# Grouped nine-tap convolution followed by three per-sample attention-weighted channel mixes

A Trainium2 kernel in raw Bass, and a series of changes to it. Each change is traced through the code, then its result is given.

A prologue turns the condition vectors into softmax weights over eight kernels, builds per-sample mixing matrices in three SBUF tables, and computes one bias vector per sample. The main loop walks 32 groups of four samples. For each group the tensor engine runs the convolution into `conv_ps`, composes three mixing matrices into one through `pair_ps` and `comp_ps`, and applies it in `mix`, with the operands of the convolution and of `mix` split into high and low float32r parts. Scalar and vector engines evacuate PSUM, make most of the splits and add the bias in `finish`, the pool engine prepares matrices, and the sync queue loads, rearranges and stores by DMA. Semaphore counts order everything: two-deep buffers are indexed by group parity, and the last two groups are written out with their own banks and waits.

## The inputs

The reference program's inputs, by name, type and shape:

~~~text
x: float32 [128, 64, 1024]
cond_128: float32 [128, 128]
fside_S_0: float32 [64]
L0_cond_weight: float32 [64, 16, 9]
L0_cond_c_weight: float32 [64, 128]
L1_cond_W0: float32 [128, 128]
L1_cond_b0: float32 [128]
L1_cond_W1: float32 [128, 128]
L1_cond_b1: float32 [128]
L1_cond_W2: float32 [128, 8]
L1_cond_b2: float32 [8]
L1_cond_weight: float32 [8, 64, 64, 1]
L1_cond_bias_k: float32 [8, 64]
L2_cond_W0: float32 [128, 128]
L2_cond_b0: float32 [128]
L2_cond_W1: float32 [128, 128]
L2_cond_b1: float32 [128]
L2_cond_W2: float32 [128, 8]
L2_cond_b2: float32 [8]
L2_cond_weight: float32 [8, 64, 64, 1]
L2_cond_bias_k: float32 [8, 64]
L3_cond_W0: float32 [128, 128]
L3_cond_b0: float32 [128]
L3_cond_W1: float32 [128, 128]
L3_cond_b1: float32 [128]
L3_cond_W2: float32 [128, 8]
L3_cond_b2: float32 [8]
L3_cond_weight: float32 [8, 64, 64, 1]
L3_cond_bias_k: float32 [8, 64]
~~~

## The kernel

This version passes the check below.

~~~python
from contextlib import ExitStack
import numpy as np
import concourse.bass as bass
from concourse import mybir
F32 = mybir.dt.float32
F32R = mybir.dt.float32r
ALU = mybir.AluOpType
ACT = mybir.ActivationFunctionType
AX_X = mybir.AxisListType.X
B, C, L = 128, 64, 1024
G, CG = 4, 16
TAPS, PAD = 9, 4
PH = 8
J = L // PH
QP = PH // 2
JX = J + 1
S = 4
NQ = B // S
PR = S // 2
D = 128
K = 8
KR = K + 1
PARTS = 3
NL = 3
N = S * J
NH = C // 2
NG = 4
TG = NH // NG
NTAB = NL * TG
BIAS_TURNS = (6, 13)
BIAS_PRODUCTS = (2, 9, 15)
CONV_AFTER = {5: (0, 0), 6: (0, 1), 7: (0, 2), 8: (0, 3), 11: (1, 0), 12: (1, 1), 14: (1, 2), 15: (1, 3), 19: (2, 0), 21: (2, 1)}
SPLIT_AT = {2: 1, 11: 2, 18: 3}
POOL_LOW = (1, 2)
ACT_ALONE = (0, 1)
DVE_ALONE = (2, 3)
YHIGH_AT = 17
YLOW_AT = 19
RS = 4
CH = 4
CW = NH * 2 * C // CH
NET = dict(cond=B, w0=NL * D, b01=2 * NL, cw=C, fcol=1, w1=NL * D, w2=NL * K)
FIRST = NET["cond"] + NET["w0"] + NET["b01"]
KEPT = dict(ident=128, parity=2)
ROW = dict(frow=C, b2=NL * K)
TOEP = dict(toep=2 * G * 128, eye_tap=2 * 128)
def columns(tile, widths):
    out, at = {}, 0
    for name, n in widths.items():
        out[name] = tile[:, at:at + n]
        at += n
    return out
def cond_resid_kernel(nc, x_h, net_h, kept_h, row_h, toep_h, mixrow_h, mats_h, out_h):
    with ExitStack() as ctx:
        def sb(name, shape, dt=F32):
            return ctx.enter_context(nc.sbuf_tensor(name, shape, dt))
        def sem(name):
            return ctx.enter_context(nc.semaphore(name))
        bank = [ctx.enter_context(nc.psum_tensor(f"bank{i}", [128, 512], F32)) for i in range(8)]
        conv_ps, mix_ps = bank[0:4], bank[4:6]
        pair_ps, comp_ps = bank[6], bank[7]
        def mix_bank(q, s):
            if isinstance(q, int) and q == NQ - 2:
                return conv_ps[s]
            if isinstance(q, int) and q == NQ - 1:
                return (mix_ps[0], mix_ps[1], pair_ps, comp_ps)[s]
            return mix_ps[s % 2]
        def result(q, par, s):
            if isinstance(q, int) and q == NQ - 1:
                return x_sb[:, 0].rearrange("p g s j -> p (g s j)")[:, s * QP * J:(s + 1) * QP * J]
            return out_sb[:, par, s, :]
        hid1_bank, hid2_bank = (bank[4], bank[6], bank[7]), bank[1:4]
        t_bank = (bank[4], bank[6], bank[7], bank[2], bank[3])
        TB = len(t_bank)
        table = [sb(f"table{n}", [128, B // 2, C]) for n in range(NL)]
        early = columns(table[2][:].rearrange("p b c -> p (b c)"), dict(net=sum(NET.values()), mixrow=NL * K * C))
        net = early["net"]
        mixrow = early["mixrow"][0:C + 1].rearrange("p (n m) -> p n m", n=NL)
        kept = sb("kept", [128, sum(KEPT.values())])
        row = sb("row", [1, sum(ROW.values())])
        part = columns(net, NET)
        cond, cw = part["cond"], part["cw"]
        ident, parity = columns(kept, KEPT).values()
        w0, w1, w2 = (part[n].rearrange("p (n m) -> p n m", n=NL) for n in ("w0", "w1", "w2"))
        b01 = part["b01"].rearrange("p (t n) -> p t n", t=2)
        fcol = part["fcol"][0:C, :]
        frow, b2 = columns(row, ROW).values()
        toep_hi = sb("toep_hi", [128, 2, G, 128], F32R)
        toep_lo = sb("toep_lo", [128, 2, G, 128], F32R)
        ybuf = sb("ybuf", [128, 2, 3, S * QP * J], F32R)
        mrow = ybuf[:, 1, 1:3].rearrange("p t f -> p (t f)")
        ones = sb("ones", [1, B])
        top = sb("top", [B, NL])
        expo = sb("expo", [B, NL, K])
        total = sb("total", [B, NL])
        recip = sb("recip", [B, NL])
        att = sb("att", [B, NL, K])
        mix_f = sb("mix_f", [128, S * G, 2, CG])
        att_pad = mix_f[:].rearrange("b a r o -> b (a r o)")[:, 0:NL * (128 + RS * KR)].bitcast(F32R)
        att_parts = att_pad.rearrange("b (n z) -> b n z", n=NL)[:, :, 0:RS * KR].rearrange(
            "b n (k t) -> b n k t", t=RS)
        att_t = sb("att_t", [128, NL, B], F32R)
        vrow = sb("vrow", [B, C])
        vcol = sb("vcol", [C + 1, B])
        vdup = sb("vdup", [B, G, 2, CG])
        beta = sb("beta", [128, B])
        x_sb = sb("x_sb", [128, 2, G, S, JX])
        x_hi = sb("x_hi", [128, 2, G, S, JX], F32R)
        x_lo = sb("x_lo", [128, 2, G, S, JX], F32R)
        conv_sb = sb("conv_sb", [128, 2, G, N])
        out_sb = sb("out_sb", [128, 2, S, QP * J])
        y_sb, y_hi, y_lo = (ybuf[:, :, t].rearrange("p r (h s j) -> p r h s j", h=QP, s=S) for t in range(3))
        y_sb = y_sb.bitcast(F32)
        mats = x_sb[:, 1].rearrange("p g s j -> p (g s j)")[:, 0:CW]
        mats_hi = conv_sb[:, 1].rearrange("p g n -> p (g n)")[:, 0:CW].bitcast(F32R)
        mats_lo = out_sb[:, 0].rearrange("p s n -> p (s n)")[:, 0:CW].bitcast(F32R)
        vadd = out_sb[:, 0].rearrange("p s n -> p (s n)")[:, CW:CW + C]
        second = columns(out_sb[:, 1].rearrange("p s n -> p (s n)"), dict(TOEP, hid1=NL * B, hid2=NL * B))
        toep, eye_tap = second["toep"], second["eye_tap"]
        toep_all = out_sb[:, 1].rearrange("p s n -> p (s n)")[:, 0:sum(TOEP.values())]
        hid1, hid2 = (second[n].rearrange("p (n b) -> p n b", n=NL) for n in ("hid1", "hid2"))
        a1_pair = sb("a1_pair", [128, 2, PR, C])
        a2_diag = sb("a2_diag", [128, 2, PR, 2 * C])
        a3_diag = sb("a3_diag", [128, 2, PR, 2 * C])
        a21_dup = sb("a21_dup", [128, 2, PR, 2, CG, G])
        mix_hi = sb("mix_hi", [128, 2, S, 128], F32R)
        mix_lo = sb("mix_lo", [128, 2, S, 128], F32R)
        net0_in, net_in, kept_in, toep_in, mats_in, mixrow_in, tab_in = (
            sem(n) for n in ("net0_in", "net_in", "kept_in", "toep_in", "mats_in", "mixrow_in", "tab_in"))
        mrow_zero = sem("mrow_zero")
        mats_hi_set, mats_lo_set, parts_zero, parts_set = (
            sem(n) for n in ("mats_hi_set", "mats_lo_set", "parts_zero", "parts_set"))
        x_in = [sem("x_in0"), sem("x_in1")]
        stored = [sem("stored0"), sem("stored1")]
        ones_set, toep_set, zeros_set = sem("ones_set"), sem("toep_set"), sem("zeros_set")
        hid1_ps, hid1_set, hid2_ps, hid2_set = sem("hid1_ps"), sem("hid1_set"), sem("hid2_ps"), sem("hid2_set")
        c0_ps, c0_set = sem("c0_ps"), sem("c0_set")
        logit_ps, centred, exp_set, att_set = sem("logit_ps"), sem("centred"), sem("exp_set"), sem("att_set")
        softmax_chain, bias_chain = sem("softmax_chain"), sem("bias_chain")
        att_t_ps, att_t_set = sem("att_t_ps"), sem("att_t_set")
        prod_ps, vrow_set, vcol_ps, vcol_set = sem("prod_ps"), sem("vrow_set"), sem("vcol_ps"), sem("vcol_set")
        tab_ps, tab_act, tab_dve = sem("tab_ps"), sem("tab_act"), sem("tab_dve")
        toep_hi_set, toep_lo_set = sem("toep_hi_set"), sem("toep_lo_set")
        xhi_set, xlo_set, conv_done, conv_out = (sem(n) for n in ("xhi_set", "xlo_set", "conv_done", "conv_out"))
        moved = [sem("moved0"), sem("moved1")]
        yhi_set, ylo_set, a3_in = sem("yhi_set"), sem("ylo_set"), sem("a3_in")
        yhi_first = sem("yhi_first")
        pair_in, a21_ps, a21_set, comp_done = sem("pair_in"), sem("a21_ps"), sem("a21_set"), sem("comp_done")
        mixf_set, mixhi_set, mixlo_set = sem("mixf_set"), sem("mixhi_set"), sem("mixlo_set")
        mix_done, out_act, out_dve = sem("mix_done"), sem("out_act"), sem("out_dve")
        def act_halves(t):
            return () if t in DVE_ALONE else (0, 1) if t in ACT_ALONE else (0,)
        def dve_halves(t):
            return () if t in ACT_ALONE else (0, 1) if t in DVE_ALONE else (1,)
        def act_banks(t):
            return sum(bool(act_halves(u)) for u in range(t))
        def dve_banks(t):
            return sum(bool(dve_halves(u)) for u in range(t))
        PEEL = 4
        def wait(eng, s, value):
            if not isinstance(value, int) or value > 0:
                eng.wait_ge(s, value)
        block = ctx.enter_context(nc.Block())
        @block.sync
        def _(sp):
            def load(q, par):
                sp.dma_start(x_sb[:, par].rearrange("p g s j -> p (g s j)"),
                             x_h[bass.ds(q * 128, 128), :]).then_inc(x_in[par], 16)
            def store(q, par):
                sp.wait_ge(out_dve, q + 1)
                sp.wait_ge(out_act, 3 * q + 3)
                sp.dma_start(out_h[bass.ds(q * 128, 128), :],
                             out_sb[:, par].rearrange("p s n -> p (s n)")).then_inc(stored[par], 16)
            def move(q, par, g):
                if g == 0:
                    wait(sp, ylo_set, q - 1)
                sp.wait_ge(conv_out, 4 * q + g + 1)
                sp.dma_start(y_sb[g::G, par].rearrange("p h s j -> p h (s j)"),
                             conv_sb[:, par, g, :]).then_inc(moved[par], 16)
            sp.dma_start(net[:, 0:FIRST], net_h[:, 0:FIRST]).then_inc(net0_in, 16)
            sp.dma_start(net[:, FIRST:], net_h[:, FIRST:]).then_inc(net_in, 16)
            sp.dma_start(row[:], row_h).then_inc(net_in, 16)
            sp.dma_start(mats, mats_h).then_inc(mats_in, 16)
            sp.dma_start(kept[:], kept_h).then_inc(kept_in, 16)
            sp.dma_start(toep_all, toep_h).then_inc(toep_in, 16)
            load(0, 0)
            sp.wait_ge(mrow_zero, 2)
            for i, (src, ready) in enumerate(((mats_hi, mats_hi_set), (mats_hi, mats_hi_set), (mats_lo, mats_lo_set))):
                sp.wait_ge(ready, 1)
                sp.dma_start(mrow[i::RS].rearrange("k (c n) -> k c n", c=CH).bitcast(F32),
                             src.bitcast(F32)).then_inc(tab_in, 16)
            sp.dma_start(mixrow, mixrow_h).then_inc(mixrow_in, 16)
            load(1, 1)
            sp.wait_ge(xhi_set, 1)
            sp.wait_ge(xlo_set, 1)
            load(2, 0)
            sp.wait_ge(tab_in, 16 * PARTS)
            for g in range(G):
                move(0, 0, g)
            def step(q, par):
                if not isinstance(q, int) or q + 2 < NQ:
                    sp.wait_ge(xhi_set, q + 1)
                    sp.wait_ge(xlo_set, q + 1)
                    load(q + 2, par)
                move(q, par, 0)
                if not isinstance(q, int) or q >= 3:
                    store(q - 3, 1 - par)
                for g in range(1, G):
                    move(q, par, g)
            for q in range(1, PEEL):
                step(q, q % 2)
            with sp.Fori(PEEL // 2, NQ // 2 - 1) as it:
                step(2 * it, 0)
                step(2 * it + 1, 1)
            step(NQ - 2, 0)
            step(NQ - 1, 1)
            store(NQ - 3, 1)
            def store_part(q, par, s):
                if s % 2 == 0:
                    sp.wait_ge(out_act, 3 * q + s // 2 + 1)
                elif s == 3 and q < NQ - 1:
                    sp.wait_ge(out_act, 3 * q + 3)
                else:
                    sp.wait_ge(out_dve, q + 1 + s // 2)
                rows = slice(q * 128, q * 128 + 128)
                sp.dma_start(out_h[rows, s * QP * J:(s + 1) * QP * J], result(q, par, s)).then_inc(stored[par], 16)
            for s in (0, 2, 3, 1):
                store_part(NQ - 2, 0, s)
            for s in range(S):
                store_part(NQ - 1, 1, s)
            sp.wait_ge(stored[0], 16 * (NQ // 2 - 1 + S))
            sp.wait_ge(stored[1], 16 * (NQ // 2 - 1 + S))
        @block.gpsimd
        def _(pool):
            nc.gpsimd.memset(ones[:], 1.0).then_inc(ones_set, 1)
            nc.gpsimd.memset(vcol[:], 1.0).then_inc(ones_set, 1)
            nc.gpsimd.memset(mrow[:, 2 * CW:].bitcast(F32), 0.0).then_inc(mrow_zero, 1)
            nc.gpsimd.memset(att_pad.bitcast(F32), 0.0).then_inc(parts_zero, 1)
            pool.wait_ge(parts_zero, 1)
            nc.gpsimd.memset(att_parts[:, :, K:KR, 0:PARTS:2].bitcast(F32), 1.0).then_inc(parts_zero, 1)
            nc.gpsimd.memset(a2_diag[:], 0.0).then_inc(zeros_set, 1)
            nc.gpsimd.memset(a3_diag[:], 0.0).then_inc(zeros_set, 1)
            pool.wait_ge(zeros_set, 2)
            pool.wait_ge(toep_in, 16)
            taps = toep.rearrange("p (d g m) -> p d g m", d=2, g=G)
            eyes = eye_tap.rearrange("p (d o m) -> p d o m", d=2, o=1)
            nc.gpsimd.tensor_tensor(taps, taps, eyes.to_broadcast([128, 2, G, 128]), ALU.add).then_inc(toep_set, 1)
            def lower_mats(q, par):
                wait(pool, a21_ps, q - 1)
                wait(pool, a3_in, 2 * q if not isinstance(q, int) or q > 1 else 0)
                here = bass.ds(PR * q, PR)
                wait(pool, pair_in, 3 * q)
                nc.gpsimd.tensor_copy(a1_pair[:, par], table[0][:, here, :]).then_inc(pair_in, 1)
                for h in range(2):
                    rows = slice(C * h, C * h + C)
                    pool.wait_ge(pair_in, 3 * q + h + 1)
                    nc.gpsimd.tensor_copy(a2_diag[rows, par, :, C * h:C * h + C],
                                          table[1][rows, here, :]).then_inc(pair_in, 1)
            def upper_mats(q, par):
                wait(pool, comp_done, q - 1)
                pool.wait_ge(pair_in, 3 * q + 3)
                here = bass.ds(PR * q, PR)
                for h in range(2):
                    rows = slice(C * h, C * h + C)
                    wait(pool, a3_in, 2 * q + h)
                    nc.gpsimd.tensor_copy(a3_diag[rows, par, :, C * h:C * h + C],
                                          table[2][rows, here, :]).then_inc(a3_in, 1)
            def tables_full(t):
                pool.wait_ge(tab_act, act_banks(t))
                pool.wait_ge(tab_dve, dve_banks(t))
            for q in POOL_LOW:
                par = q % 2
                pool.wait_ge(xhi_set, q + 1)
                wait(pool, conv_done, 4 * q - 4)
                pool.wait_ge(xlo_set, q)
                nc.gpsimd.tensor_tensor(x_lo[:, par].rearrange("p g s j -> p (g s j)"),
                                        x_sb[:, par].rearrange("p g s j -> p (g s j)"),
                                        x_hi[:, par].rearrange("p g s j -> p (g s j)").bitcast(F32),
                                        ALU.subtract).then_inc(xlo_set, 1)
            tables_full(2 * TG)
            lower_mats(0, 0)
            lower_mats(1, 1)
            pool.wait_ge(pair_in, 6)
            tables_full(NTAB)
            upper_mats(0, 0)
            upper_mats(1, 1)
            def step(q, par):
                lower_mats(q, par)
                upper_mats(q, par)
            for q in range(2, PEEL):
                step(q, q % 2)
            with pool.Fori(PEEL // 2, NQ // 2) as it:
                step(2 * it, 0)
                step(2 * it + 1, 1)
        @block.tensor
        def _(pe):
            mm = nc.tensor.matmul
            def conv(q, par, g, banks=G):
                if g == 0:
                    pe.wait_ge(xhi_set, q + 1)
                    pe.wait_ge(xlo_set, q + 1)
                wait(pe, conv_out, 4 * q + g + 1 - banks)
                o = conv_ps[g % banks][:, :].rearrange("p (s j) -> p s j", s=S)
                for i, (w, v) in enumerate(((toep_hi, x_hi), (toep_lo, x_hi), (toep_hi, x_lo))):
                    for d in range(2):
                        last = mm(o, w[:, d, g, :], v[:, par, g, :, d:d + J], start=i + d == 0, stop=i + d == 3)
                last.then_inc(conv_done, 1)
            def compose_lower(q, par):
                pe.wait_ge(pair_in, 3 * q + 3)
                wait(pe, a21_set, 2 * q)
                for pr in range(PR):
                    last = mm(pair_ps[:, C * pr:C * pr + C], a2_diag[:, par, pr, :], a1_pair[:, par, pr, :],
                              start=True, stop=True)
                last.then_inc(a21_ps, 1)
            def compose_upper(q, par):
                pe.wait_ge(a21_set, 2 * q + 2)
                pe.wait_ge(a3_in, 2 * q + 2)
                wait(pe, mixf_set, 2 * q)
                for pr in range(PR):
                    last = mm(comp_ps[:, 128 * pr:128 * pr + 128],
                              a21_dup[:, par, pr].rearrange("p r i g -> p (r i g)"), a3_diag[:, par, pr, :],
                              start=True, stop=True)
                last.then_inc(comp_done, 1)
            def mix(q, par, s):
                if s == 0:
                    pe.wait_ge(*((yhi_first, 1) if isinstance(q, int) and q == NQ - 1 else (yhi_set, q + 1)))
                    pe.wait_ge(ylo_set, q + 1)
                    pe.wait_ge(mixlo_set, q + 1)
                if isinstance(q, int) and q == NQ - 1 and s == S // 2:
                    pe.wait_ge(yhi_set, NQ)
                    pe.wait_ge(ylo_set, NQ + 1)
                if isinstance(q, int) and q == NQ - 2:
                    pe.wait_ge(conv_out, 4 * (NQ - 1) + s + 1)
                elif isinstance(q, int) and q == NQ - 1 and s < 2:
                    pe.wait_ge(out_act, 3 * (NQ - 3) + s + 2)
                elif isinstance(q, int) and q == NQ - 1:
                    pe.wait_ge(*((a21_set, 2 * NQ) if s == 2 else (mixf_set, 2 * NQ)))
                elif s == 3:
                    pe.wait_ge(out_dve, q + 1)
                else:
                    wait(pe, out_act, 3 * q + s - 1)
                m_hi, m_lo = mix_hi[:, par, s, :], mix_lo[:, par, s, :]
                v_hi, v_lo = y_hi[:, par, :, s, :], y_lo[:, par, :, s, :]
                o = mix_bank(q, s)[:, :].rearrange("p (h j) -> p h j", h=QP)
                mm(o, m_hi, v_hi, start=True, stop=False)
                mm(o, m_lo, v_hi, start=False, stop=False)
                mm(o, m_hi, v_lo, start=False, stop=True).then_inc(mix_done, 1)
            pe.wait_ge(net0_in, 16)
            for n in range(NL):
                mm(hid1_bank[n][:, 0:B], w0[:, n, :], cond, start=True, stop=True).then_inc(hid1_ps, 1)
            pe.wait_ge(net_in, 32)
            for n in range(NL):
                pe.wait_ge(hid1_set, n + 1)
                mm(hid2_bank[n][:, 0:B], w1[:, n, :], hid1[:, n, :], start=True, stop=True).then_inc(hid2_ps, 1)
            pe.wait_ge(ones_set, 2)
            logits = bank[4][:, 0:NL * K]
            mm(logits, ones[:], b2, start=True, stop=False)
            for n in range(NL):
                pe.wait_ge(hid2_set, n + 1)
                mm(logits[:, K * n:K * n + K], hid2[:, n, :], w2[:, n, :], start=False,
                   stop=n == NL - 1).then_inc(logit_ps, 1)
            mm(bank[5][:, 0:C], cond, cw, start=True, stop=False)
            mm(bank[5][:, 0:C], ones[:], frow, start=False, stop=True).then_inc(c0_ps, 1)
            mm(bank[6][0:C, 0:B], cw, cond, start=True, stop=True).then_inc(c0_ps, 1)
            def bias_products(n):
                if n == 0:
                    pe.wait_ge(mixrow_in, 16)
                    pe.wait_ge(c0_set, 2)
                else:
                    pe.wait_ge(vcol_set, n)
                mm(bank[5][:, :], vcol[:], mixrow[:, n, :], start=True, stop=True).then_inc(prod_ps, 1)
            def bias_turn(n):
                pe.wait_ge(vrow_set, n + 1)
                nc.tensor.transpose(bank[5][0:C, 0:B], vrow[:], ident).then_inc(vcol_ps, 1)
            pe.wait_ge(parts_set, 2)
            pe.wait_ge(kept_in, 16)
            for n in range(NL):
                last = nc.tensor.transpose(bank[7][:, B * n:B * n + B], att_pad[:, 128 * n:128 * n + 128].bitcast(F32),
                                           ident)
            last.then_inc(att_t_ps, 1)
            pe.wait_ge(att_t_set, 1)
            pe.wait_ge(tab_in, 16 * PARTS)
            pe.wait_ge(c0_set, 2)
            for t in range(NTAB):
                n, c = divmod(t, TG)
                if t >= TB:
                    pe.wait_ge(tab_act, act_banks(t - TB + 1))
                    pe.wait_ge(tab_dve, dve_banks(t - TB + 1))
                for i in range(NG):
                    at = 2 * C * (NG * c + i)
                    last = mm(t_bank[t % TB][:, B * i:B * i + B], mrow[:, at:at + 2 * C], att_t[:, n, :],
                              start=True, stop=True)
                last.then_inc(tab_ps, 1)
                if t in CONV_AFTER:
                    q, g = CONV_AFTER[t]
                    if (q, g) == (0, 0):
                        pe.wait_ge(toep_hi_set, 1)
                        pe.wait_ge(toep_lo_set, 1)
                    conv(q, q % 2, g, banks=2)
                if t in BIAS_PRODUCTS:
                    bias_products(BIAS_PRODUCTS.index(t))
                if t in BIAS_TURNS:
                    bias_turn(BIAS_TURNS.index(t))
            pe.wait_ge(vrow_set, NL)
            nc.tensor.transpose(bank[5][:, 0:B], vdup[:].rearrange("b g r o -> b (g r o)"),
                                ident).then_inc(vcol_ps, 1)
            conv(2, 0, 2, banks=2)
            pe.wait_ge(tab_act, act_banks(NTAB))
            pe.wait_ge(tab_dve, dve_banks(NTAB))
            compose_lower(0, 0)
            conv(2, 0, 3, banks=2)
            compose_upper(0, 0)
            compose_lower(1, 1)
            pe.wait_ge(conv_out, 12)
            conv(3, 1, 0)
            mix(0, 0, 0)
            pe.wait_ge(vcol_set, NL)
            mix(0, 0, 1)
            compose_upper(1, 1)
            mix(0, 0, 2)
            mix(0, 0, 3)
            conv(3, 1, 1)
            def step(q, par, done=0):
                for g in range(G):
                    if g >= done:
                        conv(q, par, g)
                    if g == 0:
                        compose_lower(q - 1, 1 - par)
                    mix(q - 2, par, g)
                    if g == 1:
                        compose_upper(q - 1, 1 - par)
            step(3, 1, done=2)
            with pe.Fori(PEEL // 2, NQ // 2 - 1) as it:
                step(2 * it, 0)
                step(2 * it + 1, 1)
            step(NQ - 2, 0)
            conv(NQ - 1, 1, 0)
            compose_lower(NQ - 2, 0)
            conv(NQ - 1, 1, 1)
            compose_upper(NQ - 2, 0)
            conv(NQ - 1, 1, 2)
            compose_lower(NQ - 1, 1)
            conv(NQ - 1, 1, 3)
            mix(NQ - 3, 1, 0)
            compose_upper(NQ - 1, 1)
            for s in range(1, S):
                mix(NQ - 3, 1, s)
            for s in range(S):
                mix(NQ - 2, 0, s)
            for s in range(S):
                mix(NQ - 1, 1, s)
        @block.scalar
        def _(act):
            def x_high(q, it, par):
                act.wait_ge(x_in[par], 16 * it + 16)
                wait(act, conv_done, 4 * q - 4)
                nc.scalar.activation(x_hi[:, par].rearrange("p g s j -> p (g s j)"),
                                     x_sb[:, par].rearrange("p g s j -> p (g s j)"), ACT.Copy).then_inc(xhi_set, 1)
            def conv_copy(q, it, par, g, banks=G):
                act.wait_ge(conv_done, 4 * q + g + 1)
                if g == 0:
                    wait(act, moved[par], 16 * G * it)
                nc.scalar.activation(conv_sb[:, par, g, :], conv_ps[g % banks][:, :], ACT.Copy).then_inc(conv_out, 1)
            def y_high(q, it, par):
                act.wait_ge(moved[par], 16 * G * it + 16 * G)
                if par == 1:
                    act.wait_ge(tab_ps, NTAB)
                nc.scalar.activation(y_hi[:, par].rearrange("p h s j -> p (h s j)"),
                                     y_sb[:, par].rearrange("p h s j -> p (h s j)"), ACT.Copy).then_inc(yhi_set, 1)
            def a21_copy(q, par):
                act.wait_ge(a21_ps, q + 1)
                wait(act, comp_done, q - 1)
                for pr in range(PR):
                    src = pair_ps[:, C * pr:C * pr + C].rearrange("p (o g i) -> p o i g", g=G, o=1)
                    nc.scalar.activation(a21_dup[:, par, pr], src.to_broadcast([128, 2, CG, G]),
                                         ACT.Copy).then_inc(a21_set, 1)
            def mix_high(q, par):
                act.wait_ge(mixf_set, 2 * q + 2)
                nc.scalar.activation(mix_hi[:, par].rearrange("p s n -> p (s n)"),
                                     mix_f[:].rearrange("p a r o -> p (a r o)"), ACT.Copy).then_inc(mixhi_set, 1)
            def finish(q, it, par, s):
                act.wait_ge(mix_done, 4 * q + s + 1)
                if s == 0 and not (isinstance(q, int) and q == NQ - 1):
                    wait(act, stored[par], 16 * it)
                nc.scalar.activation(result(q, par, s), mix_bank(q, s)[:, :], ACT.Identity,
                                     bias=beta[:, bass.ds(S * q + s, 1)]).then_inc(out_act, 1)
            for n in range(NL):
                act.wait_ge(hid1_ps, n + 1)
                if n == 0:
                    act.wait_ge(net0_in, 16)
                nc.scalar.activation(hid1[:, n, :], hid1_bank[n][:, 0:B], ACT.Gelu,
                                     bias=b01[:, 0, n:n + 1]).then_inc(hid1_set, 1)
            for n in range(NL):
                act.wait_ge(hid2_ps, n + 1)
                nc.scalar.activation(hid2[:, n, :], hid2_bank[n][:, 0:B], ACT.Gelu,
                                     bias=b01[:, 1, n:n + 1]).then_inc(hid2_set, 1)
            act.wait_ge(centred, 1)
            nc.scalar.activation(expo[:], expo[:], ACT.Exp).then_inc(exp_set, 1)
            act.wait_ge(toep_set, 1)
            nc.scalar.activation(toep_hi[:].rearrange("p d g m -> p (d g m)"), toep,
                                 ACT.Copy).then_inc(toep_hi_set, 1)
            x_high(0, 0, 0)
            def table_bank(t):
                n, c = divmod(t, TG)
                act.wait_ge(tab_ps, t + 1)
                for half in act_halves(t):
                    src = t_bank[t % TB][C * half:C * half + C, :].rearrange("m (i p h) -> m p i h", i=NG, h=2)
                    at = NH * half + NG * c
                    for h in range(2):
                        last = nc.scalar.activation(table[n][C * h:C * h + C, :, at:at + NG],
                                                    src[:, :, :, h], ACT.Copy)
                    if half == act_halves(t)[-1]:
                        last.then_inc(tab_act, 1)
            for t in range(NTAB):
                table_bank(t)
                if t - 1 in CONV_AFTER:
                    q, g = CONV_AFTER[t - 1]
                    conv_copy(q, q // 2, q % 2, g, banks=2)
                if t == YHIGH_AT:
                    y_high(0, 0, 0)
                if t in SPLIT_AT:
                    q = SPLIT_AT[t]
                    x_high(q, q // 2, q % 2)
                if t - 1 in BIAS_TURNS:
                    act.wait_ge(vcol_ps, BIAS_TURNS.index(t - 1) + 1)
                    nc.scalar.activation(vcol[0:C, :], bank[5][0:C, 0:B], ACT.Copy).then_inc(vcol_set, 1)
            conv_copy(2, 1, 0, 2, banks=2)
            a21_copy(0, 0)
            y_high(1, 0, 1)
            conv_copy(2, 1, 0, 3, banks=2)
            act.wait_ge(vcol_ps, NL)
            nc.scalar.activation(beta[:], bank[5][:, 0:B], ACT.Copy).then_inc(vcol_set, 1)
            a21_copy(1, 1)
            mix_high(0, 0)
            conv_copy(3, 1, 1, 0)
            act.wait_ge(vcol_set, NL)
            finish(0, 0, 0, 0)
            x_high(4, 2, 0)
            mix_high(1, 1)
            finish(0, 0, 0, 2)
            def step(q, it, par, it_next, done=0):
                if not done and (not isinstance(q, int) or q + 1 < NQ):
                    x_high(q + 1, it_next, 1 - par)
                finish(q - 3, 0, 1 - par, 3)
                if not done:
                    conv_copy(q, it, par, 0)
                a21_copy(q - 1, 1 - par)
                finish(q - 2, it - 1, par, 0)
                conv_copy(q, it, par, 1)
                conv_copy(q, it, par, 2)
                mix_high(q - 1, 1 - par)
                finish(q - 2, it - 1, par, 2)
                conv_copy(q, it, par, 3)
            step(3, 1, 1, 2, done=1)
            with act.Fori(PEEL // 2, NQ // 2 - 1) as it:
                step(2 * it, it, 0, it)
                step(2 * it + 1, it, 1, it + 1)
            step(NQ - 2, NQ // 2 - 1, 0, NQ // 2 - 1)
            finish(NQ - 4, 0, 0, 3)
            conv_copy(NQ - 1, NQ // 2 - 1, 1, 0)
            a21_copy(NQ - 2, 0)
            conv_copy(NQ - 1, NQ // 2 - 1, 1, 1)
            mix_high(NQ - 2, 0)
            conv_copy(NQ - 1, NQ // 2 - 1, 1, 2)
            a21_copy(NQ - 1, 1)
            conv_copy(NQ - 1, NQ // 2 - 1, 1, 3)
            finish(NQ - 3, NQ // 2 - 2, 1, 0)
            finish(NQ - 3, NQ // 2 - 2, 1, 2)
            act.wait_ge(mix_done, 4 * (NQ - 2))
            mix_high(NQ - 1, 1)
            finish(NQ - 3, NQ // 2 - 2, 1, 3)
            act.wait_ge(moved[1], 16 * G * (NQ // 2))
            nc.scalar.activation(y_hi[:, 1, :, S // 2:, :], y_sb[:, 1, :, S // 2:, :], ACT.Copy).then_inc(yhi_set, 1)
            finish(NQ - 2, NQ // 2 - 1, 0, 0)
            finish(NQ - 2, NQ // 2 - 1, 0, 2)
            finish(NQ - 2, NQ // 2 - 1, 0, 3)
            finish(NQ - 1, NQ // 2 - 1, 1, 0)
            finish(NQ - 1, NQ // 2 - 1, 1, 2)
        @block.vector
        def _(dve):
            def x_low(q, par):
                dve.wait_ge(xhi_set, q + 1)
                wait(dve, conv_done, 4 * q - 4)
                nc.vector.tensor_tensor(x_lo[:, par].rearrange("p g s j -> p (g s j)"),
                                        x_sb[:, par].rearrange("p g s j -> p (g s j)"),
                                        x_hi[:, par].rearrange("p g s j -> p (g s j)").bitcast(F32),
                                        ALU.subtract).then_inc(xlo_set, 1)
            def y_high(q, it, par):
                dve.wait_ge(moved[par], 16 * G * it + 16 * G)
                wait(dve, mix_done, 4 * q - 4)
                v, hi = (t[:, par].rearrange("p h s j -> p (h s j)") for t in (y_sb, y_hi))
                nc.vector.tensor_copy(hi, v).then_inc(yhi_set, 1)
            def y_low(q, par):
                dve.wait_ge(yhi_set, q + 1)
                v, hi, lo = (t[:, par].rearrange("p h s j -> p (h s j)") for t in (y_sb, y_hi, y_lo))
                nc.vector.tensor_tensor(lo, v, hi.bitcast(F32), ALU.subtract).then_inc(ylo_set, 1)
            def mix_full(q):
                dve.wait_ge(comp_done, q + 1)
                src = comp_ps[:, 0:S * C].rearrange("p (a o) -> p a o", o=CG)
                for r in range(2):
                    nc.vector.tensor_scalar(mix_f[:, :, r, :], src, parity[:, r:r + 1], None,
                                            ALU.mult).then_inc(mixf_set, 1)
            def mix_low(q, par):
                dve.wait_ge(mixhi_set, q + 1)
                nc.vector.tensor_tensor(mix_lo[:, par].rearrange("p s n -> p (s n)"),
                                        mix_f[:].rearrange("p a r o -> p (a r o)"),
                                        mix_hi[:, par].rearrange("p s n -> p (s n)").bitcast(F32),
                                        ALU.subtract).then_inc(mixlo_set, 1)
            def finish(q, it, par, s):
                dve.wait_ge(mix_done, 4 * q + s + 1)
                if s == 1 and not (isinstance(q, int) and q == NQ - 1):
                    wait(dve, stored[par], 16 * it)
                nc.vector.tensor_scalar(result(q, par, s), mix_bank(q, s)[:, :],
                                        beta[:, bass.ds(S * q + s, 1)], None, ALU.add).then_inc(out_dve, 1)
            def bias_sum(n):
                dve.wait_ge(prod_ps, n + 1)
                if n == 0:
                    dve.wait_ge(c0_set, 2)
                terms = mix_f[:].rearrange("b g r i -> b (g r i)").rearrange("b (k c) -> b k c", k=K)
                nc.vector.tensor_tensor(terms, bank[5][:, :].rearrange("b (k c) -> b k c", k=K),
                                        att[:, n, :].unsqueeze(2).to_broadcast([B, K, C]),
                                        ALU.mult).then_inc(bias_chain, 1)
                dve.wait_ge(bias_chain, 3 * n + 1)
                nc.vector.tensor_reduce(vadd, terms.rearrange("b k c -> b c k"), AX_X,
                                        ALU.add).then_inc(bias_chain, 1)
                dve.wait_ge(bias_chain, 3 * n + 2)
                nc.vector.tensor_tensor(vrow[:], vrow[:], vadd, ALU.add).then_inc(bias_chain, 1)
                dve.wait_ge(bias_chain, 3 * n + 3)
                if n < NL - 1:
                    nc.vector.tensor_copy(top[:, 0:1], vrow[:, 0:1]).then_inc(vrow_set, 1)
                else:
                    src = vrow[:].rearrange("b (g o i) -> b g o i", g=G, o=1)
                    nc.vector.tensor_copy(vdup[:], src.to_broadcast([B, G, 2, CG])).then_inc(vrow_set, 1)
            nc.vector.memset(mrow[:, 0:2 * CW].bitcast(F32), 0.0).then_inc(mrow_zero, 1)
            dve.wait_ge(mats_in, 16)
            nc.vector.tensor_copy(mats_hi, mats).then_inc(mats_hi_set, 1)
            dve.wait_ge(mats_hi_set, 1)
            nc.vector.tensor_tensor(mats_lo, mats, mats_hi.bitcast(F32), ALU.subtract).then_inc(mats_lo_set, 1)
            logits = bank[4][:, 0:NL * K].rearrange("b (n k) -> b n k", n=NL)
            dve.wait_ge(logit_ps, NL)
            nc.vector.tensor_reduce(top[:], logits, AX_X, ALU.max).then_inc(softmax_chain, 1)
            dve.wait_ge(softmax_chain, 1)
            nc.vector.tensor_tensor(expo[:], logits, top[:].unsqueeze(2).to_broadcast([B, NL, K]),
                                    ALU.subtract).then_inc(centred, 1)
            dve.wait_ge(exp_set, 1)
            nc.vector.tensor_reduce(total[:], expo[:], AX_X, ALU.add).then_inc(softmax_chain, 1)
            dve.wait_ge(softmax_chain, 2)
            nc.vector.reciprocal(recip[:], total[:]).then_inc(softmax_chain, 1)
            dve.wait_ge(softmax_chain, 3)
            nc.vector.tensor_tensor(att[:], expo[:], recip[:].unsqueeze(2).to_broadcast([B, NL, K]),
                                    ALU.mult).then_inc(att_set, 1)
            dve.wait_ge(parts_zero, 2)
            dve.wait_ge(att_set, 1)
            twice = att[:].unsqueeze(3).to_broadcast([B, NL, K, 2])
            high = att_parts[:, :, 0:K, 0:PARTS:2]
            nc.vector.tensor_copy(high, twice).then_inc(parts_set, 1)
            dve.wait_ge(parts_set, 1)
            nc.vector.tensor_tensor(att_parts[:, :, 0:K, 1], att[:], high[:, :, :, 0].bitcast(F32),
                                    ALU.subtract).then_inc(parts_set, 1)
            dve.wait_ge(c0_ps, 2)
            nc.vector.tensor_copy(vrow[:], bank[5][:, 0:C]).then_inc(c0_set, 1)
            dve.wait_ge(ones_set, 2)
            nc.vector.tensor_scalar(vcol[0:C, :], bank[6][0:C, 0:B], fcol, None, ALU.add).then_inc(c0_set, 1)
            dve.wait_ge(att_t_ps, 1)
            nc.vector.tensor_copy(att_t[:], bank[7][:, 0:NL * B].rearrange("k (n b) -> k n b", n=NL)).then_inc(att_t_set, 1)
            dve.wait_ge(toep_hi_set, 1)
            nc.vector.tensor_tensor(toep_lo[:].rearrange("p d g m -> p (d g m)"), toep,
                                    toep_hi[:].rearrange("p d g m -> p (d g m)").bitcast(F32),
                                    ALU.subtract).then_inc(toep_lo_set, 1)
            x_low(0, 0)
            def table_bank(t):
                n, c = divmod(t, TG)
                dve.wait_ge(tab_ps, t + 1)
                for half in dve_halves(t):
                    src = t_bank[t % TB][C * half:C * half + C, :].rearrange("m (i p h) -> m p i h", i=NG, h=2)
                    at = NH * half + NG * c
                    for h in range(2):
                        last = nc.vector.tensor_copy(table[n][C * h:C * h + C, :, at:at + NG], src[:, :, :, h])
                    if half == dve_halves(t)[-1]:
                        last.then_inc(tab_dve, 1)
            for t in range(NTAB):
                table_bank(t)
                q = SPLIT_AT.get(t - 1)
                if q is not None and q not in POOL_LOW:
                    dve.wait_ge(xlo_set, q)
                    x_low(q, q % 2)
                if t - 1 in BIAS_PRODUCTS:
                    bias_sum(BIAS_PRODUCTS.index(t - 1))
                if t == YLOW_AT:
                    y_low(0, 0)
            mix_full(0)
            mix_low(0, 0)
            y_low(1, 1)
            dve.wait_ge(vcol_set, NL)
            finish(0, 0, 0, 1)
            mix_full(1)
            mix_low(1, 1)
            dve.wait_ge(xlo_set, 4)
            def step(q, it, par, it_prev):
                if not isinstance(q, int) or q + 1 < NQ:
                    x_low(q + 1, 1 - par)
                y_high(q - 1, it_prev, 1 - par)
                finish(q - 2, it - 1, par, 1)
                mix_full(q - 1)
                y_low(q - 1, 1 - par)
                mix_low(q - 1, 1 - par)
            step(3, 1, 1, 1)
            with dve.Fori(PEEL // 2, NQ // 2 - 1) as it:
                step(2 * it, it, 0, it - 1)
                step(2 * it + 1, it, 1, it)
            step(NQ - 2, NQ // 2 - 1, 0, NQ // 2 - 2)
            y_high(NQ - 2, NQ // 2 - 1, 0)
            dve.wait_ge(mixlo_set, NQ - 2)
            mix_full(NQ - 2)
            y_low(NQ - 2, 0)
            mix_low(NQ - 2, 0)
            dve.wait_ge(mixlo_set, NQ - 1)
            mix_full(NQ - 1)
            finish(NQ - 3, NQ // 2 - 2, 1, 1)
            def y_low_half(h):
                dve.wait_ge(*((yhi_first, 1) if h == 0 else (yhi_set, NQ)))
                half = (slice(None), 1, slice(None), slice(2 * h, 2 * h + 2))
                nc.vector.tensor_tensor(y_lo[half], y_sb[half], y_hi[half].bitcast(F32),
                                        ALU.subtract).then_inc(ylo_set, 1)
            mix_low(NQ - 1, 1)
            dve.wait_ge(moved[1], 16 * G * (NQ // 2))
            nc.vector.tensor_copy(y_hi[:, 1, :, 0:S // 2, :], y_sb[:, 1, :, 0:S // 2, :]).then_inc(yhi_first, 1)
            y_low_half(0)
            y_low_half(1)
            finish(NQ - 2, NQ // 2 - 1, 0, 1)
            finish(NQ - 1, NQ // 2 - 1, 1, 1)
            finish(NQ - 1, NQ // 2 - 1, 1, 3)
def toeplitz(weight):
    w = weight.reshape(G, CG, CG, TAPS)
    out = np.zeros((CG, PH, 2, G, 2, CG, QP), weight.dtype)
    for p in range(PH):
        for n in range(PH):
            for d in range(2):
                tap = p + PH * d - n
                if 0 <= tap < TAPS:
                    out[:, p, d, :, n % 2, :, n // 2] = w[:, :, :, tap].transpose(2, 0, 1)
    return out.reshape(128, 2, G, 128)
def kernel(**inputs):
    import concourse.bacc as bacc
    from concourse.bass_utils import run_bass_kernel_spmd
    a = {k: np.asarray(v) for k, v in inputs.items()}
    f = np.float32
    mixes = [f"L{n}_cond_" for n in (1, 2, 3)]
    x = np.pad(a["x"], ((0, 0), (0, 0), (PAD, PH - PAD)))
    x = x.reshape(NQ, S, G, CG, JX, PH).transpose(0, 3, 5, 2, 1, 4).reshape(NQ * 128, G * S * JX)
    eye_tap = np.zeros((CG, PH, 2, 2, CG, QP), f)
    for c in range(CG):
        for n in range(PH):
            d, p = divmod(n + PAD, PH)
            eye_tap[c, p, d, n % 2, c, n // 2] = 1
    parity = np.zeros((2, CG, G, 2), f)
    parity[0, :, :, 0] = 1
    parity[1, :, :, 1] = 1
    eye = np.eye(C, dtype=f)
    def table_rows(w, m_is_out):
        w = np.concatenate([w, eye[None]])
        w = w if m_is_out else w.transpose(0, 2, 1)
        return w.reshape(KR, C, 2, NH).transpose(0, 3, 2, 1)
    def pack(parts, widths):
        parts = [np.asarray(parts[n]).reshape(-1, w) for n, w in widths.items()]
        rows = max(len(p) for p in parts)
        return np.concatenate([np.pad(p, ((0, rows - len(p)), (0, 0))) for p in parts], 1)
    ws = [a[p + "weight"].reshape(K, C, C) for p in mixes]
    net = {
        "cond": a["cond_128"].T,
        "w0": np.stack([a[p + "W0"] for p in mixes], 1),
        "w1": np.stack([a[p + "W1"] for p in mixes], 1),
        "w2": np.stack([a[p + "W2"] for p in mixes], 1),
        "b01": np.stack([np.stack([a[p + b] for p in mixes], 1) for b in ("b0", "b1")], 1),
        "cw": a["L0_cond_c_weight"].T,
        "fcol": a["fside_S_0"],
    }
    biask = np.stack([a[p + "bias_k"].reshape(K * C) for p in mixes])
    arrays = {
        "x": x,
        "net": pack(net, NET),
        "kept": pack({"ident": np.eye(128, dtype=f), "parity": parity.reshape(128, 2)}, KEPT),
        "row": pack({"frow": a["fside_S_0"], "b2": np.concatenate([a[p + "b2"] for p in mixes])}, ROW),
        "toep": pack({"toep": toeplitz(a["L0_cond_weight"]), "eye_tap": eye_tap}, TOEP),
        "mixrow": np.concatenate([np.stack([w.transpose(2, 0, 1).reshape(C, K * C) for w in ws], 1),
                                  biask[None]]),
        "mats": np.pad(np.stack([table_rows(w, n == 0) for n, w in enumerate(ws)]).reshape(NL * KR, CH * CW),
                       ((0, 128 // RS - NL * KR), (0, 0))).reshape(128, CW),
    }
    nc = bacc.Bacc("TRN2", target_bir_lowering=False, num_devices=1)
    sent, args = {}, []
    for name, v in arrays.items():
        v = np.ascontiguousarray(v)
        sent[f"in_{name}"] = v
        args.append(nc.dram_tensor(f"in_{name}", v.shape, mybir.dt.from_np(v.dtype), kind="ExternalInput").ap())
    args.append(nc.dram_tensor("out", (NQ * 128, S * QP * J), F32, kind="ExternalOutput").ap())
    cond_resid_kernel(nc, *args)
    got = run_bass_kernel_spmd(nc, [sent], core_ids=[0]).results[0]["out"]
    return got.reshape(NQ, G, 2, CG, S, QP, J).transpose(0, 4, 1, 3, 6, 5, 2).reshape(B, C, L)
~~~

## The check

Each version is built for the chip and then run in the instruction-level simulator with its race detector on. The run must end, and the outputs must be finite and agree with the reference within bounds. A version can fail by a data race (a PSUM bank conflict among them), a semaphore race, a deadlock, NaN or inf, wrong values, a read of memory that it has not written, or a refusal by the build. The simulator fills memory that was never written with NaN and refuses most reads of bytes that still belong to an earlier tile.

## Change 1, to the kernel above

~~~diff
--- before.py
+++ after.py
@@ -608,9 +608,9 @@
                                         ALU.subtract).then_inc(mixlo_set, 1)
             def finish(q, it, par, s):
                 dve.wait_ge(mix_done, 4 * q + s + 1)
-                if s == 1 and not (isinstance(q, int) and q == NQ - 1):
+                if s == 1:
                     wait(dve, stored[par], 16 * it)
-                nc.vector.tensor_scalar(result(q, par, s), mix_bank(q, s)[:, :],
+                nc.vector.tensor_scalar(out_sb[:, par, s, :], mix_ps[s % 2][:, :],
                                         beta[:, bass.ds(S * q + s, 1)], None, ALU.add).then_inc(out_dve, 1)
             def bias_sum(n):
                 dve.wait_ge(prod_ps, n + 1)
~~~

The vector engine's `finish` now always reads `mix_ps[s % 2]`, writes `out_sb` and, at `s == 1`, waits on `stored[par]`, in the last groups too. Two things are to be checked: whether `mix_ps[s % 2]` is the bank `mix` filled for the slices of groups `NQ - 2` and `NQ - 1` finished here, and whether `store_part` reads group `NQ - 1` from the buffer `finish` wrote.

Vector `finish` of group 30, slice 1, waits for `mix_done` at 122, after which `mix` has filled `conv_ps[1]`. It now reads `mix_ps[1]`, `bank[5]`, which still holds slice 3 of group 29. The next writer of `bank[5]` is `mix` of group 31, slice 1. Its line `pe.wait_ge(out_act, 3 * (NQ - 3) + s + 2)` asks for 90, the scalar engine's slice 3 of group 29. The nearest vector event it has seen is `ylo_set` at 32, raised by `y_low_half(0)`, and the vector stream issues `y_low_half(1)` and only then this `finish`. No wait covers the new read, so the tensor write and the vector read of `bank[5]` are unordered.

`store_part` sends group 31 from `result(q, par, s)`, a region of `x_sb[:, 0]`, while slices 1 and 3 are now left in `out_sb[:, 1]`. Slice 3 is also read from `mix_ps[1]` although `mix` filled `comp_ps`. Both are value faults seen only when outputs are compared, so the unordered access to `bank[5]` is met first.

Verdict: it fails with a data race.

Result: the version failed with a data race.

~~~text
PsumBankConflict: PSUM bank conflict (core 0): PE WRITE(bank5) and the earlier DVE READ(bank5) both use PSUM bank 5, partitions 0-31, and nothing orders them: the earlier instruction is DVE instruction #294 and engine PE is only synchronized with DVE instructions through #292. Two engines may not access one 2048-byte PSUM bank within the same 32-partition quadrant at the same time, reads included and whether or not their bytes overlap (here partitions 0-127 on DVE and 0-127 on PE): the bank is one single-ported RAM per partition and the hardware does not arbitrate. On trn2 the NEFF runs to completion and NRT reports TRAINIUM_NC_ERROR_TYPE_PSUM_COLLISION (NRT_EXEC_COMPLETED_WITH_ERR, code 1004), a colliding read can return corrupted data and a colliding Activation or DVE write is mostly dropped; measured for every pairing of a PE write, an Activation read or write and a DVE read or write in one block, clean across quadrants and across banks. Order the two with a semaphore wait, or put them on different banks. (neuron-cc's scheduler fences such pairs, in a pass concourse does not run; Tile serializes the accesses to each PSUM bank.)
[cut]
~~~

## Change 2, to the kernel above

~~~diff
--- before.py
+++ after.py
@@ -65,10 +65,6 @@
             if isinstance(q, int) and q == NQ - 1:
                 return (mix_ps[0], mix_ps[1], pair_ps, comp_ps)[s]
             return mix_ps[s % 2]
-        def result(q, par, s):
-            if isinstance(q, int) and q == NQ - 1:
-                return x_sb[:, 0].rearrange("p g s j -> p (g s j)")[:, s * QP * J:(s + 1) * QP * J]
-            return out_sb[:, par, s, :]
         hid1_bank, hid2_bank = (bank[4], bank[6], bank[7]), bank[1:4]
         t_bank = (bank[4], bank[6], bank[7], bank[2], bank[3])
         TB = len(t_bank)
@@ -144,7 +140,6 @@
         xhi_set, xlo_set, conv_done, conv_out = (sem(n) for n in ("xhi_set", "xlo_set", "conv_done", "conv_out"))
         moved = [sem("moved0"), sem("moved1")]
         yhi_set, ylo_set, a3_in = sem("yhi_set"), sem("ylo_set"), sem("a3_in")
-        yhi_first = sem("yhi_first")
         pair_in, a21_ps, a21_set, comp_done = sem("pair_in"), sem("a21_ps"), sem("a21_set"), sem("comp_done")
         mixf_set, mixhi_set, mixlo_set = sem("mixf_set"), sem("mixhi_set"), sem("mixlo_set")
         mix_done, out_act, out_dve = sem("mix_done"), sem("out_act"), sem("out_dve")
@@ -223,7 +218,7 @@
                 else:
                     sp.wait_ge(out_dve, q + 1 + s // 2)
                 rows = slice(q * 128, q * 128 + 128)
-                sp.dma_start(out_h[rows, s * QP * J:(s + 1) * QP * J], result(q, par, s)).then_inc(stored[par], 16)
+                sp.dma_start(out_h[rows, s * QP * J:(s + 1) * QP * J], out_sb[:, par, s]).then_inc(stored[par], 16)
             for s in (0, 2, 3, 1):
                 store_part(NQ - 2, 0, s)
             for s in range(S):
@@ -323,11 +318,11 @@
                 last.then_inc(comp_done, 1)
             def mix(q, par, s):
                 if s == 0:
-                    pe.wait_ge(*((yhi_first, 1) if isinstance(q, int) and q == NQ - 1 else (yhi_set, q + 1)))
+                    pe.wait_ge(yhi_set, q + 1)
                     pe.wait_ge(ylo_set, q + 1)
                     pe.wait_ge(mixlo_set, q + 1)
                 if isinstance(q, int) and q == NQ - 1 and s == S // 2:
-                    pe.wait_ge(yhi_set, NQ)
+                    pe.wait_ge(yhi_set, NQ + 1)
                     pe.wait_ge(ylo_set, NQ + 1)
                 if isinstance(q, int) and q == NQ - 2:
                     pe.wait_ge(conv_out, 4 * (NQ - 1) + s + 1)
@@ -480,9 +475,9 @@
                                      mix_f[:].rearrange("p a r o -> p (a r o)"), ACT.Copy).then_inc(mixhi_set, 1)
             def finish(q, it, par, s):
                 act.wait_ge(mix_done, 4 * q + s + 1)
-                if s == 0 and not (isinstance(q, int) and q == NQ - 1):
+                if s == 0:
                     wait(act, stored[par], 16 * it)
-                nc.scalar.activation(result(q, par, s), mix_bank(q, s)[:, :], ACT.Identity,
+                nc.scalar.activation(out_sb[:, par, s, :], mix_ps[s % 2][:, :], ACT.Identity,
                                      bias=beta[:, bass.ds(S * q + s, 1)]).then_inc(out_act, 1)
             for n in range(NL):
                 act.wait_ge(hid1_ps, n + 1)
@@ -565,12 +560,16 @@
             a21_copy(NQ - 1, 1)
             conv_copy(NQ - 1, NQ // 2 - 1, 1, 3)
             finish(NQ - 3, NQ // 2 - 2, 1, 0)
+            mix_high(NQ - 1, 1)
             finish(NQ - 3, NQ // 2 - 2, 1, 2)
-            act.wait_ge(mix_done, 4 * (NQ - 2))
-            mix_high(NQ - 1, 1)
             finish(NQ - 3, NQ // 2 - 2, 1, 3)
             act.wait_ge(moved[1], 16 * G * (NQ // 2))
-            nc.scalar.activation(y_hi[:, 1, :, S // 2:, :], y_sb[:, 1, :, S // 2:, :], ACT.Copy).then_inc(yhi_set, 1)
+            act.wait_ge(mix_done, 4 * (NQ - 2))
+            def y_high_half(h):
+                nc.scalar.activation(y_hi[:, 1, :, 2 * h:2 * h + 2, :], y_sb[:, 1, :, 2 * h:2 * h + 2, :],
+                                     ACT.Copy).then_inc(yhi_set, 1)
+            y_high_half(0)
+            y_high_half(1)
             finish(NQ - 2, NQ // 2 - 1, 0, 0)
             finish(NQ - 2, NQ // 2 - 1, 0, 2)
             finish(NQ - 2, NQ // 2 - 1, 0, 3)
@@ -608,9 +607,9 @@
                                         ALU.subtract).then_inc(mixlo_set, 1)
             def finish(q, it, par, s):
                 dve.wait_ge(mix_done, 4 * q + s + 1)
-                if s == 1 and not (isinstance(q, int) and q == NQ - 1):
+                if s == 1:
                     wait(dve, stored[par], 16 * it)
-                nc.vector.tensor_scalar(result(q, par, s), mix_bank(q, s)[:, :],
+                nc.vector.tensor_scalar(out_sb[:, par, s, :], mix_bank(q, s)[:, :],
                                         beta[:, bass.ds(S * q + s, 1)], None, ALU.add).then_inc(out_dve, 1)
             def bias_sum(n):
                 dve.wait_ge(prod_ps, n + 1)
@@ -718,13 +717,11 @@
             mix_full(NQ - 1)
             finish(NQ - 3, NQ // 2 - 2, 1, 1)
             def y_low_half(h):
-                dve.wait_ge(*((yhi_first, 1) if h == 0 else (yhi_set, NQ)))
+                dve.wait_ge(yhi_set, NQ + h)
                 half = (slice(None), 1, slice(None), slice(2 * h, 2 * h + 2))
                 nc.vector.tensor_tensor(y_lo[half], y_sb[half], y_hi[half].bitcast(F32),
                                         ALU.subtract).then_inc(ylo_set, 1)
             mix_low(NQ - 1, 1)
-            dve.wait_ge(moved[1], 16 * G * (NQ // 2))
-            nc.vector.tensor_copy(y_hi[:, 1, :, 0:S // 2, :], y_sb[:, 1, :, 0:S // 2, :]).then_inc(yhi_first, 1)
             y_low_half(0)
             y_low_half(1)
             finish(NQ - 2, NQ // 2 - 1, 0, 1)
~~~

Final results go to `out_sb`, the scalar engine's `finish` reads `mix_ps[s % 2]`, that engine makes both last `y_hi` halves under `yhi_set`, and `mix_high(NQ - 1, 1)` moves earlier. Two things are to be checked: whether scalar `finish` reads the banks `mix` wrote for the last two groups, and whether `mix(NQ - 3, 1, s)` has finished reading `mix_hi[:, 1]` before `mix_high(NQ - 1, 1)` overwrites it.

`mix` still writes `mix_bank(q, s)`: `conv_ps[s]` for group 30, and `pair_ps` for slice 2 of group 31. Scalar `finish` reads `mix_ps[0]`, `mix_ps[0]` and `mix_ps[1]` for slices 0, 2 and 3 of group 30, and `mix_ps[0]` for slice 2 of group 31. Those four slices come from the wrong banks. They stand later in the scalar stream than `mix_high(NQ - 1, 1)`, so the second place is met first.

`mix_high(NQ - 1, 1)` rewrites all of `mix_hi[:, 1]`. The `finish` before it has waited for `mix_done` at 117, slice 0 of group 29. Its own wait is `mixf_set` at 64, from `mix_full(NQ - 1)`, which needs `comp_done` at 32. The tensor engine issues that `compose_upper(NQ - 1, 1)` between slice 0 and slice 1 of `mix(NQ - 3, 1, s)`. Slices 1 to 3, each reading `mix_hi[:, 1, s]` until `mm(o, m_hi, v_lo, start=False, stop=True)`, are covered by no wait; `act.wait_ge(mix_done, 4 * (NQ - 2))` now comes after the overwrite. The write to `mix_hi` races with slice 1's read.

Verdict: it fails with a data race.

Result: the version failed with a data race.

~~~text
RaceCondition: Single-core race (core 0)
WRITE(mix_hi) without proper synchronization with prior op READ(mix_hi) which is PE instruction #1368, but this WRITE is only synchronized with PE instructions through #1365.
Prior Instruction I-1095 :  PE Matmult out=[dt.float32@bank5_set:[[512, 128], [1, 512]]] in=[dt.float32r@ybuf_set+10368:[[12288, 128], [512, 4], [1, 128]], dt.float32r@mix_hi_set+640:[[1024, 128], [1, 128]]] start_tensor_calc=False stop_tensor_calc=True tile_size=(128, 128) tile_position=(0, 0)  update:S[mix_done]++1
Current Instruction I-1537 : ACT Activation wait:S[mixf_set]>=64 out=[dt.float32r@mix_hi_set+512:[[1024, 128], [1, 512]]] in=[dt.float32@mix_f_set:[[512, 128], [1, 512]], 0, 1, 0] func=ActivationFunctionType.Copy  update:S[mixhi_set]++1
~~~

## Change 3, to the kernel above

~~~diff
--- before.py
+++ after.py
@@ -65,10 +65,6 @@
             if isinstance(q, int) and q == NQ - 1:
                 return (mix_ps[0], mix_ps[1], pair_ps, comp_ps)[s]
             return mix_ps[s % 2]
-        def result(q, par, s):
-            if isinstance(q, int) and q == NQ - 1:
-                return x_sb[:, 0].rearrange("p g s j -> p (g s j)")[:, s * QP * J:(s + 1) * QP * J]
-            return out_sb[:, par, s, :]
         hid1_bank, hid2_bank = (bank[4], bank[6], bank[7]), bank[1:4]
         t_bank = (bank[4], bank[6], bank[7], bank[2], bank[3])
         TB = len(t_bank)
@@ -223,7 +219,7 @@
                 else:
                     sp.wait_ge(out_dve, q + 1 + s // 2)
                 rows = slice(q * 128, q * 128 + 128)
-                sp.dma_start(out_h[rows, s * QP * J:(s + 1) * QP * J], result(q, par, s)).then_inc(stored[par], 16)
+                sp.dma_start(out_h[rows, s * QP * J:(s + 1) * QP * J], out_sb[:, par, s]).then_inc(stored[par], 16)
             for s in (0, 2, 3, 1):
                 store_part(NQ - 2, 0, s)
             for s in range(S):
@@ -480,9 +476,9 @@
                                      mix_f[:].rearrange("p a r o -> p (a r o)"), ACT.Copy).then_inc(mixhi_set, 1)
             def finish(q, it, par, s):
                 act.wait_ge(mix_done, 4 * q + s + 1)
-                if s == 0 and not (isinstance(q, int) and q == NQ - 1):
+                if s == 0:
                     wait(act, stored[par], 16 * it)
-                nc.scalar.activation(result(q, par, s), mix_bank(q, s)[:, :], ACT.Identity,
+                nc.scalar.activation(out_sb[:, par, s, :], mix_bank(q, s)[:, :], ACT.Identity,
                                      bias=beta[:, bass.ds(S * q + s, 1)]).then_inc(out_act, 1)
             for n in range(NL):
                 act.wait_ge(hid1_ps, n + 1)
@@ -608,9 +604,9 @@
                                         ALU.subtract).then_inc(mixlo_set, 1)
             def finish(q, it, par, s):
                 dve.wait_ge(mix_done, 4 * q + s + 1)
-                if s == 1 and not (isinstance(q, int) and q == NQ - 1):
+                if s == 1:
                     wait(dve, stored[par], 16 * it)
-                nc.vector.tensor_scalar(result(q, par, s), mix_bank(q, s)[:, :],
+                nc.vector.tensor_scalar(out_sb[:, par, s, :], mix_bank(q, s)[:, :],
                                         beta[:, bass.ds(S * q + s, 1)], None, ALU.add).then_inc(out_dve, 1)
             def bias_sum(n):
                 dve.wait_ge(prod_ps, n + 1)
~~~

The last group's results now go to `out_sb[:, 1]` instead of `x_sb[:, 0]`, with both `finish` functions waiting on `stored[par]` there as well. Two things are to be checked: whether the wait on `stored[1]` holds every `finish` write of group `NQ - 1` until `store(NQ - 3, 1)` has read `out_sb[:, 1]`, and whether `stored[1]` can reach that value without any store of group `NQ - 1`.

`store(NQ - 3, 1)` reads all of `out_sb[:, 1]`. Group 31 calls `finish` with `it` equal to 15, so scalar slice 0 and vector slice 1 wait for `stored[1]` at 240. Whole stores on that semaphore are groups 1, 3, up to 29: 15 transfers of 16, exactly 240, so the count is short until every one has landed. Slice 2 follows slice 0 on the scalar engine and slice 3 follows slice 1 on the vector engine, behind those waits. All four writes are held.

The only further increments of `stored[1]` are from `store_part(NQ - 1, 1, s)`. Its first slice needs `out_act` at 94, raised by the `finish` that has itself waited for 240, so no part can pad the count. `store(NQ - 3, 1)` precedes every part on the sync queue and needs `out_dve` at 30 and `out_act` at 90, both from group 29, which each engine finishes before group 31. No circle closes. The parts then read `out_sb[:, 1]` at `out_act` 94 and 95 and `out_dve` 32 and 33, and the closing wait of 304 equals 15 whole stores plus four parts.

Verdict: it passes the check.

Result: the version passed the check.

## Change 4, on top of change 3

~~~diff
--- before.py
+++ after.py
@@ -714,7 +714,7 @@
             mix_full(NQ - 1)
             finish(NQ - 3, NQ // 2 - 2, 1, 1)
             def y_low_half(h):
-                dve.wait_ge(*((yhi_first, 1) if h == 0 else (yhi_set, NQ)))
+                dve.wait_ge(yhi_set, NQ + h)
                 half = (slice(None), 1, slice(None), slice(2 * h, 2 * h + 2))
                 nc.vector.tensor_tensor(y_lo[half], y_sb[half], y_hi[half].bitcast(F32),
                                         ALU.subtract).then_inc(ylo_set, 1)
~~~

Both calls of `y_low_half` now wait on `yhi_set` at `NQ + h`, in place of `yhi_first` for the first half and `yhi_set` at `NQ` for the second. Two things are to be checked: whether the increments of `yhi_set` add up to `NQ + 1`, and whether `y_low_half(0)` is ordered after the `tensor_copy` that writes its half of `y_hi` and increments `yhi_first`.

`yhi_set` is raised by scalar `y_high` for groups 0 and 1, by vector `y_high` for groups 2 to 30, and once by the scalar copy of slices `S // 2:` of group 31: 2 + 29 + 1 = 32. The copy of slices `0:S // 2` raises `yhi_first` instead. `NQ + h` asks for 32 and then 33, so `y_low_half(1)` could never start, `ylo_set` would stay at 32, and `mix` of group 31, slice 2, would wait for 33 forever.

`y_low_half(0)` comes earlier in the vector stream. It subtracts `y_hi[half]` over slices 0 and 1, which the `tensor_copy` directly before it writes. Its wait, `yhi_set` at 32, is satisfied by the scalar copy of slices 2 and 3 and says nothing about the vector copy, whose only signal is `yhi_first`. Sitting on one engine does not help: the Trainium skill's VectorE page measures a read of a tile just written by the preceding vector instruction as stale without a semaphore. This read of `y_hi` inside `ybuf` races with its write, and it is met before the missing increment.

Verdict: it fails with a data race.

Result: the version failed with a data race.

~~~text
RaceCondition: Single-core race (core 0)
READ(ybuf) without proper synchronization with prior op WRITE(ybuf) which is DVE instruction #291, but this READ is only synchronized with DVE instructions through #289.
Prior Instruction I-1857 : DVE TensorCopy wait:S[moved1]>=1024 out=[dt.float32r@ybuf_set+8192:[[12288, 128], [512, 4], [1, 256]]] in=[dt.float32@ybuf_set+6144:[[12288, 128], [512, 4], [1, 256]]]  update:S[yhi_first]++1
Current Instruction I-1859 : DVE TensorTensor wait:S[yhi_set]>=32 out=[dt.float32r@ybuf_set+10240:[[12288, 128], [512, 4], [1, 256]]] in=[dt.float32@ybuf_set+6144:[[12288, 128], [512, 4], [1, 256]], dt.float32@ybuf_set+8192:[[12288, 128], [512, 4], [1, 256]]] op=AluOpType.subtract  update:S[ylo_set]++1
~~~

## Change 5, on top of change 3

~~~diff
--- before.py
+++ after.py
@@ -210,22 +210,16 @@
                 step(2 * it + 1, 1)
             step(NQ - 2, 0)
             step(NQ - 1, 1)
-            store(NQ - 3, 1)
-            def store_part(q, par, s):
-                if s % 2 == 0:
-                    sp.wait_ge(out_act, 3 * q + s // 2 + 1)
-                elif s == 3 and q < NQ - 1:
-                    sp.wait_ge(out_act, 3 * q + 3)
-                else:
-                    sp.wait_ge(out_dve, q + 1 + s // 2)
-                rows = slice(q * 128, q * 128 + 128)
-                sp.dma_start(out_h[rows, s * QP * J:(s + 1) * QP * J], out_sb[:, par, s]).then_inc(stored[par], 16)
-            for s in (0, 2, 3, 1):
-                store_part(NQ - 2, 0, s)
-            for s in range(S):
-                store_part(NQ - 1, 1, s)
-            sp.wait_ge(stored[0], 16 * (NQ // 2 - 1 + S))
-            sp.wait_ge(stored[1], 16 * (NQ // 2 - 1 + S))
+            for q in range(NQ - 3, NQ - 1):
+                store(q, q % 2)
+            for h in range(2):
+                sp.wait_ge(out_act, 3 * (NQ - 1) + h + 1)
+                sp.wait_ge(out_dve, NQ + h)
+                rows = slice((NQ - 1) * 128, NQ * 128)
+                sp.dma_start(out_h[rows, h * 2 * QP * J:(h + 1) * 2 * QP * J],
+                             out_sb[:, 1, 2 * h:2 * h + 2].rearrange("p s n -> p (s n)")).then_inc(stored[1], 16)
+            sp.wait_ge(stored[0], 16 * (NQ // 2))
+            sp.wait_ge(stored[1], 16 * (NQ // 2 + 1))
         @block.gpsimd
         def _(pool):
             nc.gpsimd.memset(ones[:], 1.0).then_inc(ones_set, 1)
@@ -319,7 +313,7 @@
                 last.then_inc(comp_done, 1)
             def mix(q, par, s):
                 if s == 0:
-                    pe.wait_ge(*((yhi_first, 1) if isinstance(q, int) and q == NQ - 1 else (yhi_set, q + 1)))
+                    pe.wait_ge(yhi_set, q + 1)
                     pe.wait_ge(ylo_set, q + 1)
                     pe.wait_ge(mixlo_set, q + 1)
                 if isinstance(q, int) and q == NQ - 1 and s == S // 2:
~~~

Group `NQ - 2` is now stored whole and group `NQ - 1` in two halves, and `mix` waits on `yhi_set` instead of `yhi_first` for the last group. Two things are to be checked: whether `mix(NQ - 1, 1, 0)` is still ordered after the `y_hi` copy that increments `yhi_first`, and whether the `out_act`, `out_dve` and `stored` thresholds match the slices each store covers.

`mix(NQ - 1, 1, 0)` waits for `yhi_set` at 32 and, on the next line, `ylo_set` at 32. `y_low` for groups 0 to 30 raises `ylo_set` to 31, so the 32nd increment is that of `y_low_half(0)`, which waits by `(yhi_first, 1)` for the copy of slices 0 and 1. The order therefore runs from the copy through `y_low_half(0)` to `mix`. The 32nd increment of `yhi_set` is the scalar copy of slices 2 and 3, which needs `mix_done` at 120 and `moved[1]` at 1024, neither of which depends on group 31's `mix`.

`store(NQ - 2, 0)` asks for `out_dve` 31 and `out_act` 93: slice 1, and slices 0, 2 and 3, of group 30. Half 0 asks for `out_act` 94 and `out_dve` 32, slices 0 and 1 of group 31; half 1 asks for 95 and 33, slices 2 and 3. Each half covers 1024 columns. `stored[0]` collects 16 whole stores, 256, and `stored[1]` 15 whole stores and two halves, 272, matching `16 * (NQ // 2)` and `16 * (NQ // 2 + 1)`. `store(NQ - 3, 1)` still comes first, so `finish` of group 31 gets its 240.

Verdict: it passes the check.

Result: the version passed the check.

## Change 6, on top of change 3

~~~diff
--- before.py
+++ after.py
@@ -319,7 +319,7 @@
                 last.then_inc(comp_done, 1)
             def mix(q, par, s):
                 if s == 0:
-                    pe.wait_ge(*((yhi_first, 1) if isinstance(q, int) and q == NQ - 1 else (yhi_set, q + 1)))
+                    pe.wait_ge(yhi_set, q + 1)
                     pe.wait_ge(ylo_set, q + 1)
                     pe.wait_ge(mixlo_set, q + 1)
                 if isinstance(q, int) and q == NQ - 1 and s == S // 2:
~~~

At `s == 0` of the last group, `mix` now waits for `yhi_set` to reach `q + 1`, as in every other group, instead of for `yhi_first`. Two things are to be checked: whether the remaining waits order `mix(NQ - 1, 1, 0)` after the vector engine's copy into the first half of `y_hi`, and whether `yhi_set` reaches `NQ` without depending on that `mix`.

Slices 0 and 1 of `y_hi[:, 1]` are written by the vector `tensor_copy` that raises `yhi_first`. `y_low_half(0)` waits for it through `(yhi_first, 1)` and then raises `ylo_set`. The calls of `y_low` for groups 0 to 30 account for 31 increments, so `pe.wait_ge(ylo_set, q + 1)`, 32, passes only after `y_low_half(0)`, and so after the copy. `mix(NQ - 1, 1, 0)` is ordered behind both the high and the low half it reads, and slice 1 follows it on the tensor queue.

`yhi_set` gets 31 increments from `y_high` of groups 0 to 30 and one from the scalar copy of slices `S // 2:`, 32 in all, the value `q + 1` now asks for. In the scalar stream that copy follows the waits for `mix_done` at 120, `mixf_set` at 64 and `moved[1]` at 1024. These come from `mix` of group 29, from `compose_upper(NQ - 1, 1)` by way of `mix_full`, and from 16 odd groups of four moves at 16 each. The tensor engine issues its share before `mix(NQ - 1, 1, 0)`, and the moves need `conv_out` up to 128, earlier `ylo_set` counts and, ahead of them on the sync queue, the loads and the stores of groups up to 28. No circle forms, and the wait is met.

Verdict: it passes the check.

Result: the version passed the check.
